# A change to a kernel

A Trainium2 kernel in Tile for eight cores. Each change is traced through the code before it is run; then its result is given, and at the end why.

## The inputs

From the reference program:

~~~python
kernel_name = 'mk_adaln_d1_jaxref_r4_19d30b'
~~~

The reference program's inputs, by name, type and shape, before any split over the cores:

~~~text
L0_attn_x: bfloat16 [1, 4096, 256]
L0_attn_W_attn: bfloat16 [256, 768]
L0_attn_W_proj: bfloat16 [256, 256]
L0_ffn_W: bfloat16 [256, 256]
L0_ffn_b: bfloat16 [256]
L0_ffn_lora_down: bfloat16 [4, 100]
L0_ffn_lora_up: bfloat16 [50, 4]
L0_ffn_down_aux: bfloat16 [100, 256]
L0_ffn_up_aux: bfloat16 [256, 50]
L0_c: bfloat16 [1, 256]
L0_wmod: bfloat16 [256, 1536]
~~~

## The kernel

This version passes the check below.

~~~python
import math
import numpy as np
import concourse.bass as bass
import concourse.tile as tile
from concourse import mybir
from concourse.kernels.custom_comms.mesh import tile_mesh_allgather_device, tile_mesh_alltoall_device
ENG = mybir.EngineType
F32 = mybir.dt.float32
BF = mybir.dt.bfloat16
I32 = mybir.dt.int32
AF = mybir.ActivationFunctionType
OP = mybir.AluOpType
AX = mybir.AxisListType
GROUPS = [list(range(8))]
T, C, HD = 4096, 256, 16
NB = T // 128
NC = T // 512
SCALE = 0.25
SHIFT_RAW = 60.0 / SCALE
DEN_LIMIT = 1.0e37
def input_shard_spec():
    return {}
def kernel(tc: tile.TileContext, ins: dict, outs: list) -> None:
    nc = tc.nc
    out = outs[0]
    x = ins["L0_attn_x"]
    pid = nc.partition_id()
    import contextlib
    with contextlib.ExitStack() as es:
        const = es.enter_context(tc.tile_pool(name="const", bufs=1))
        big = es.enter_context(tc.tile_pool(name="big", bufs=1))
        work = es.enter_context(tc.tile_pool(name="work", bufs=3))
        ppool = es.enter_context(tc.tile_pool(name="ppool", bufs=8))
        pdpool = es.enter_context(tc.tile_pool(name="pdpool", bufs=6))
        jpool = es.enter_context(tc.tile_pool(name="jpool", bufs=6))
        spool = es.enter_context(tc.tile_pool(name="spsum", bufs=3, space=bass.MemoryType.PSUM))
        apool = es.enter_context(tc.tile_pool(name="apsum", bufs=1, space=bass.MemoryType.PSUM))
        prep = es.enter_context(tc.tile_pool(name="prep", bufs=1, space=bass.MemoryType.PSUM))
        early = [True]
        def prep_tile(shape, dt=F32, big_bank=True):
            if early[0] and big_bank:
                return spool.tile(shape, dt, tag="S", name="prep")
            return prep.tile(shape, dt, tag="prep", name="prep")
        LASTP = 2
        ORDER = [7, 6, 1, 0, 3, 2, 5, 4]
        xl = const.tile([128, 5, C], BF, name="xl")
        for b0, b1 in ((0, 2), (2, 5)):
            nc.sync.dma_start(out=xl[:, b0:b1, :],
                              in_=x[0].rearrange("(b p) c -> p b c", p=128)[:, NB - 5 + b0:NB - 5 + b1, :])
        ccol = const.tile([128, 2], BF, name="ccol")
        nc.scalar.dma_start(out=ccol[:], in_=ins["L0_c"][0, :].rearrange("(k p) -> p k", p=128))
        xres = const.tile([128, 4, C], BF, name="xres")
        xrv = x[0].rearrange("(a r j) c -> j r a c", a=4, r=8)
        wmod = const.tile([128, 2, 1536], BF, name="wmod")
        wmv = ins["L0_wmod"].rearrange("(k p) n -> p k n", p=128)
        wl = const.tile([128, 2, 3, 32], BF, name="wl")
        wav = ins["L0_attn_W_attn"].rearrange("(k p) (t r c) -> p k t r c", p=128, t=3, r=8)
        nc.scalar.dma_start(out=wmod[:, :, 0:512], in_=wmv[:, :, 0:512])
        nc.scalar.preload_act_table_set("natural_log_exp_and_others")
        nc.sync.dma_start(out=xres[:, 0:1, :], in_=xrv[:, bass.ds(pid, 1), 0, :])
        for k in range(2):
            nc.sync.dma_start(out=wl[:, k], in_=wav[:, k, :, bass.ds(pid, 1), :].rearrange("p t r c -> p t (r c)"))
        nc.sync.dma_start(out=xres[:, 1:4, :], in_=xrv[:, bass.ds(pid, 1), 1:4, :].rearrange("j r a c -> j (r a) c"))
        nc.sync.dma_start(out=wmod[:, :, 512:1536], in_=wmv[:, :, 512:1536])
        wp = const.tile([32, 8, C], BF, name="wp")
        nc.sync.dma_start(out=wp[:], in_=ins["L0_attn_W_proj"].rearrange("(r p) c -> p r c", p=32))
        wf = const.tile([128, 2, C], BF, name="wf")
        nc.sync.dma_start(out=wf[:], in_=ins["L0_ffn_W"].rearrange("(k p) c -> p k c", p=128))
        ld = const.tile([4, 100], BF, name="ld")
        nc.sync.dma_start(out=ld[:], in_=ins["L0_ffn_lora_down"][:, :])
        lu = const.tile([50, 4], BF, name="lu")
        nc.sync.dma_start(out=lu[:], in_=ins["L0_ffn_lora_up"][:, :])
        da = const.tile([100, C], BF, name="da")
        nc.sync.dma_start(out=da[:], in_=ins["L0_ffn_down_aux"][:, :])
        ua = const.tile([128, 2, 50], BF, name="ua")
        nc.sync.dma_start(out=ua[:], in_=ins["L0_ffn_up_aux"].rearrange("(k p) c -> p k c", p=128))
        bB = const.tile([128, C], BF, name="bB")
        nc.sync.dma_start(out=bB[:], in_=ins["L0_ffn_b"].rearrange("(o c) -> o c", o=1).broadcast_to((128, C)))
        ident = const.tile([128, 128], BF, name="ident")
        minm = const.tile([128, 128], BF, name="minm")
        mneg = const.tile([128, 128], BF, name="mneg")
        onesh = const.tile([128, 2, 32], BF, name="onesh")
        kbias = const.tile([128, 1], F32, name="kbias")
        krow = const.tile([128, 2], F32, name="krow")
        dt_tile = const.tile([128, 640], BF, name="dt")
        mp = [const.tile([128, 4, 64], BF, name=f"mp{i}") for i in range(2)]
        vp = big.tile([128, NB, 64], BF, name="vp")
        dd = const.tile([128, 640], F32, name="dd")
        eps = const.tile([128, 1], F32, name="eps")
        XF = C + 2
        og = [const.tile([128, XF], BF, name=f"og{i}") for i in range(4)]
        E = [big.tile([128, 8, XF], BF, name=f"E{i}") for i in range(4)]
        wkq = const.tile([128, 2, 128], BF, name="wkq")
        wk, wq = wkq[:, :, 0:64], wkq[:, :, 64:128]
        hl = const.tile([128, 4, 2, 128], BF, name="hl")
        hT = [big.tile([128, 8, 2, 128], BF, name=f"hT{i}") for i in range(4)]
        KT = big.tile([128, T], BF, name="KT")
        dmax = const.tile([128, NC], F32, name="dmax")
        modc = const.tile([128, 4, 2], F32, name="modc")
        QZ = [big.tile([128, T], BF, name=f"QZ{h}") for h in range(2)]
        hL = const.tile([128, 2, 5, 128], BF, name="hL")
        s3 = const.tile([128, 2, 3], BF, name="s3")
        sa_, ca_, sb_, cb_ = 0, 1, 2, 3
        def pool_constants_1():
            nc.gpsimd.memset(ident[:], 1.0)
            nc.gpsimd.affine_select(out=ident[:], in_=ident[:], pattern=[[-1, 128]], compare_op=OP.is_equal,
                                    fill=0.0, base=0, channel_multiplier=1)
            nc.gpsimd.memset(krow[:], 0.0)
            nc.gpsimd.affine_select(out=krow[:], in_=krow[:], pattern=[[-32, 2]], compare_op=OP.not_equal,
                                    fill=1.0, base=-16, channel_multiplier=1)
            nc.gpsimd.iota(dd[:], pattern=[[1, 640]], base=-15, channel_multiplier=-1,
                           allow_small_or_imprecise_dtypes=True)
        def pool_constants_2():
            nc.gpsimd.memset(minm[:], 3.3e38)
            nc.gpsimd.affine_select(out=minm[:], in_=minm[:], pattern=[[1, 128]], compare_op=OP.is_ge,
                                    fill=0.0, base=0, channel_multiplier=-1)
            nc.gpsimd.memset(mneg[:], 0.0)
            nc.gpsimd.affine_select(out=mneg[:], in_=mneg[:], pattern=[[-1, 128]], compare_op=OP.is_ge,
                                    fill=-1.0e30, base=0, channel_multiplier=1)
            nc.gpsimd.memset(onesh[:], 0.0)
            nc.gpsimd.memset(onesh[:, 0, 0:16], 1.0)
            nc.gpsimd.memset(onesh[:, 1, 16:32], 1.0)
        def decay_weights():
            u = const.tile([128, 640], F32, name="du")
            nc.vector.tensor_scalar(u[:], dd[:], 1e-12, 496.0, op0=OP.max, op1=OP.min)
            nc.scalar.activation(u[:], u[:], AF.Ln, scale=1.0 / 496.0)
            yield
            nc.scalar.activation(u[:], u[:], AF.Exp, scale=1.0 / math.e)
            yield
            nc.vector.tensor_scalar(u[:], u[:], -1.0, 1.0, op0=OP.mult, op1=OP.add)
            nc.vector.scalar_tensor_tensor(dt_tile[:], dd[:], 496.0, u[:], op0=OP.is_lt, op1=OP.mult)
            yield
        def silu_parts():
            sg = const.tile([128, 2], F32, name="sg")
            nc.scalar.activation(sg[:], ccol[:], AF.Exp, scale=-1.0)
            nc.scalar.activation(sg[:], sg[:], AF.Ln, bias=1.0)
            nc.scalar.activation(sg[:], sg[:], AF.Exp, scale=-1.0)
            sl = const.tile([128, 2], F32, name="sl")
            nc.gpsimd.tensor_tensor(sl[:], sg[:], ccol[:], op=OP.mult)
            res = const.tile([128, 2], F32, name="res")
            nc.gpsimd.tensor_copy(s3[:, :, 0], sl[:])
            nc.gpsimd.tensor_tensor(res[:], sl[:], s3[:, :, 0], op=OP.subtract)
            nc.gpsimd.tensor_copy(s3[:, :, 1], res[:])
            nc.gpsimd.tensor_tensor(res[:], res[:], s3[:, :, 1], op=OP.subtract)
            nc.gpsimd.tensor_copy(s3[:, :, 2], res[:])
        def mod_columns(vs, slot):
            modp = prep_tile([128, 4, 3], big_bank=False)
            for vi, v in enumerate(vs):
                for cc in range(2):
                    for k in range(2):
                        nc.tensor.matmul(modp[:, 2 * vi + cc, :],
                                         wmod[:, k, 256 * v + 128 * cc:256 * v + 128 * cc + 128],
                                         s3[:, k, :], start=(k == 0), stop=(k == 1))
            yield
            nc.vector.reduce_sum(modc[:, slot:slot + 2, :].rearrange("p a b -> p (a b)"), modp[:], axis=AX.X)
            nc.vector.tensor_scalar(modc[:, slot + 1, :], modc[:, slot + 1, :], 1.0, None, op0=OP.add)
            yield
        def qk_weights():
            for k in range(2):
                for t, w in ((0, wq), (1, wk)):
                    nc.gpsimd.tensor_copy(w[:, k, :].rearrange("p (h d) -> p h d", h=2)[:, :, 0:16],
                                          wl[:, k, t, :].rearrange("p (h d) -> p h d", h=2))
        def rstd_of(var_ap, n):
            v = work.tile([128, n], F32, tag="nv", name="nv")
            nc.scalar.activation(v[:], var_ap, AF.Ln, bias=eps[:])
            nc.scalar.activation(v[:], v[:], AF.Exp, scale=-0.5)
            return v
        def ln_tiles(n, name):
            return (const.tile([128, n, 6], F32, name=name + "s"), const.tile([128, n, 2], F32, name=name + "m"),
                    const.tile([128, n], F32, name=name + "r"))
        def ln_rstd(mv, rs):
            nc.scalar.activation(rs[:], mv[:, :, 1], AF.Ln, bias=eps[:])
            nc.scalar.activation(rs[:], rs[:], AF.Exp, scale=-0.5)
        def ln_norm(src, mv, rs, n, engines, name):
            xn = const.tile([128, n, C], BF, name=name + "n")
            if "s" in engines or "p" in engines:
                nmr = const.tile([128, n], F32, name=name + "b")
                nc.vector.scalar_tensor_tensor(nmr[:], mv[:, :, 0], -1.0, rs[:], op0=OP.mult, op1=OP.mult)
            for a in range(n):
                if engines[a] == "v":
                    nc.vector.tensor_scalar(xn[:, a, :], src[:, a, :], mv[:, a, 0:1], rs[:, a:a + 1],
                                            op0=OP.subtract, op1=OP.mult)
                elif engines[a] == "s":
                    nc.scalar.activation(xn[:, a, :], src[:, a, :], AF.Identity, bias=nmr[:, a:a + 1],
                                         scale=rs[:, a:a + 1])
                else:
                    nc.gpsimd.tensor_scalar(xn[:, a, :], src[:, a, :], rs[:, a:a + 1], nmr[:, a:a + 1],
                                            op0=OP.mult, op1=OP.add)
            return xn
        def ln_mod(dst, xn, n, engines):
            tps = [prep_tile([128, n, 128], BF) for _ in range(2)]
            for k in range(2):
                for a in range(n):
                    nc.tensor.transpose(tps[k][:, a, :], xn[:, a, 128 * k:128 * k + 128], ident[:])
            for k in range(2):
                if engines[k] == "s":
                    nc.scalar.activation(dst[k], tps[k][:], AF.Identity,
                                         bias=modc[:, sa_, k:k + 1], scale=modc[:, ca_, k:k + 1])
                else:
                    nc.vector.tensor_scalar(dst[k], tps[k][:], modc[:, ca_, k:k + 1], modc[:, sa_, k:k + 1],
                                            op0=OP.mult, op1=OP.add)
        def h_gather(p):
            tile_mesh_allgather_device(tc, hT[p][:], hl[:, p], "R p k f -> S p R k f", replica_groups=GROUPS)
        def hslice(c, k):
            if c == NC - 1:
                return hL[:, k, 1:5, :]
            return hT[c // 2][:, 4 * (c % 2):4 * (c % 2) + 4, k, :]
        def four(t, c):
            return t[:, 512 * c:512 * c + 512].rearrange("p (a j) -> p a j", a=4)
        def project(w, c, psum, last=True):
            for k in range(2):
                nc.tensor.matmul(psum[:], w[:, k, :], hslice(c, k), start=(k == 0), stop=(k == 1 and last))
        def kq_stage(c, eng="v"):
            kp = prep_tile([128, 4, 128])
            project(wkq, c, kp)
            yield
            if eng == "s":
                nc.scalar.activation(four(KT, c), kp[:], AF.Identity, bias=kbias[:])
            else:
                nc.vector.tensor_scalar(four(KT, c), kp[:], kbias[:], None, op0=OP.add)
            for h in range(2):
                nc.sync.dma_start(out=QZ[h][32 * h:32 * h + 32, 512 * c:512 * c + 512],
                                  in_=KT[64 + 32 * h:96 + 32 * h, 512 * c:512 * c + 512])
            yield
        def v_stage(p):
            v_ = prep_tile([128, 8, 32])
            for a in range(8):
                for k in range(2):
                    nc.tensor.matmul(v_[:, a, :], hT[p][:, a, k, :], wl[:, k, 2, :], start=(k == 0), stop=(k == 1))
            yield
            nc.vector.tensor_copy(vp[:, 8 * p:8 * p + 8, :].rearrange("p a (h d) -> p a h d", h=4)[:, :, 0:4:3, :],
                                  v_[:].rearrange("p a (h d) -> p a h d", h=2))
            yield
        def put_max(c, mx, h, shift):
            nc.vector.tensor_scalar(mp[c % 2][:, :, 32 * h + 16], mx[:, :, h], -1.0, -shift, op0=OP.mult, op1=OP.add)
        def sample_max(c):
            mx = work.tile([128, 4, 2], F32, tag="mx", name="mx")
            for h in range(2):
                sp = prep_tile([128, 4, 128])
                for a2 in range(4):
                    a = 4 * c + a2
                    kb = max(a - 1, 0)
                    nc.tensor.matmul(sp[:, a2, :], QZ[h][:, 128 * a:128 * a + 128],
                                     KT[:, 128 * kb:128 * kb + 128], start=True, stop=(a != 0))
                    if a == 0:
                        nc.tensor.matmul(sp[:, a2, :], ident[:], mneg[:], start=False, stop=True)
                yield
                nc.vector.reduce_max(mx[:, :, h], sp[:], axis=AX.X)
                put_max(c, mx, h, SHIFT_RAW)
                yield
        def place_max(c):
            qp = prep_tile([64, 4, 128])
            for a in range(4):
                nc.tensor.matmul(qp[:, a, :], mp[c % 2][:, a, :], ident[:], start=True, stop=True)
            yield
            mr = work.tile([64, 512], BF, tag="mr", name="mr")
            nc.vector.tensor_copy(mr[:].rearrange("p (a j) -> p a j", a=4), qp[:])
            for h in range(2):
                r = 32 * h + 16
                nc.sync.dma_start(out=QZ[h][r:r + 1, 512 * c:512 * c + 512], in_=mr[r:r + 1, :])
            yield
        def place_full(c, qps):
            for h in range(2):
                for a in range(4):
                    nc.tensor.matmul(qps[h][:, a, :], mp[c % 2][:, a, 32 * h:32 * h + 32], ident[:],
                                     start=False, stop=(a == 3))
            nc.scalar.copy(four(QZ[0], c)[0:32], qps[0][:])
            nc.vector.tensor_copy(four(QZ[1], c)[32:64], qps[1][:])
        def project_heads(c):
            qps = [prep_tile([32, 4, 128]), prep_tile([32, 4, 128], big_bank=False)]
            for h in range(2):
                project(wq[:, :, 32 * h:32 * h + 32], c, qps[h], last=False)
            return qps
        def prep_q(c):
            yield from sample_max(c)
            yield from place_max(c)
        zeros = const.tile([128, 512], BF, name="zeros")
        nc.vector.memset(zeros[:], 0.0)
        def keep_warm(n):
            w_ = prep_tile([128, 512], big_bank=False)
            for _ in range(n):
                nc.tensor.matmul(w_[:], zeros[:, 0:128], zeros[:], start=True, stop=True)
        def run(gen):
            for _ in gen:
                pass
        class Tile_:
            pass
        def attention(chunks, bg, on_chunk_end, mask_first=False):
            tl = []
            tail_c = list(chunks)[-1]
            for c in chunks:
                first = len(tl)
                far = 512 * (c - 1)
                nr = (far + 1023) // 1024
                for kr in range(nr):
                    for a, h in [(a, h) for a in range(4) for h in range(2)]:
                        t = Tile_()
                        t.far, t.c, t.a, t.h, t.kr = True, c, a, h, kr
                        t.k0, t.w = 1024 * kr, min(1024, far - 1024 * kr)
                        t.dve_sum = c >= 4 and len(tl) % 2 == 0
                        t.den, t.y = [], []
                        t.needs = [("k", kk) for kk in range(2 * kr, 2 * kr + t.w // 512)]
                        tl.append(t)
                d = 4 * c
                units = [[(b, 0, 512, 0)] for b in range(max(d - 4, 0), d + 1)]
                units += [[(d + 1, 128, 384, 0), (d + 3, 384, 128, 384)], [(d + 2, 256, 256, 0)]]
                if c == tail_c:
                    units = units[-3:] + units[-4::-1]
                nden = [0] * 4
                near = []
                for u in units:
                    t = Tile_()
                    t.far, t.c, t.u = False, c, u
                    t.w = sum(x_[2] for x_ in u)
                    t.needs = [("k", b // 4) for (b, _, _, _) in u]
                    t.vneeds = [("v", b // 8) for (b, _, _, _) in u]
                    t.den, t.y = [], []
                    for h in range(2):
                        for (b, q0, w, col) in u:
                            off = 512 * c + q0 - 128 * b
                            wb = max(0, min(w, 640 - off))
                            for i in range(w // 128):
                                sb = q0 // 128 + i
                                t.den.append([sb, h, col + 128 * i, nden[sb] == 0, False])
                                nden[sb] += 1
                            for i in range(wb // 128):
                                t.y.append([q0 // 128 + i, h, col + 128 * i, b, False, False])
                    near.append(t)
                seen = set()
                for t in reversed(near):
                    if nr and c != tail_c:
                        break
                    for es_ in (t.y, t.den):
                        for e in reversed(es_):
                            if e[0] not in seen:
                                seen.add(e[0])
                                e[-1] = True
                far_tiles = tl[first:]
                del tl[first:]
                nf, nn = len(far_tiles), len(near)
                taken = 0
                for i in range(nn + 1):
                    lead = nf // 2 if c == NC - 1 else nf // (nn + 1)
                    upto = nf if i == nn else min(nf, lead + i * (nf - lead) // (nn - 3 if c == tail_c else nn))
                    tl += far_tiles[taken:upto]
                    taken = upto
                    if i < nn:
                        tl.append(near[i])
                for i, t in enumerate(tl[first:]):
                    t.first, t.last, t.nr = i == 0, i == len(tl) - first - 1, nr
                    t.sums = nr > 0 and t is far_tiles[-1]
                    t.closes = t.sums and c != tail_c
                    t.adds = nr > 0 and c == tail_c and t is near[-3]
            n = len(tl)
            accs, dps, dhl = {}, {}, {}
            def qk(t):
                t.S = spool.tile([128, 2, 512], F32, tag="S", name="S")
                if t.far:
                    q = slice(512 * t.c + 128 * t.a, 512 * t.c + 128 * t.a + 128)
                    for i in range(t.w // 512):
                        nc.tensor.matmul(t.S[:, i, :], QZ[t.h][:, q], KT[:, t.k0 + 512 * i:t.k0 + 512 * i + 512],
                                         start=True, stop=True)
                else:
                    for (b, q0, w, col) in t.u:
                        mask = mask_first and b >= 4 * t.c
                        for h in range(2):
                            nc.tensor.matmul(t.S[:, h, col:col + w], KT[:, 128 * b:128 * b + 128],
                                             QZ[h][:, 512 * t.c + q0:512 * t.c + q0 + w], start=True, stop=not mask)
                            if mask:
                                nc.tensor.matmul(t.S[:, h, col:col + 128], mneg[:], ident[:], start=False, stop=True)
            def exp(t):
                if t.far:
                    if t.c not in dps:
                        dps[t.c] = work.tile([128, 4, 2, 3], F32, tag="dps", name="dps")
                    t.junk = jpool.tile([128, 1024], BF, tag="junk", name="junk")
                    src = t.S[:, 0:t.w // 512, :].rearrange("p a b -> p (a b)")
                    if t.dve_sum:
                        nc.scalar.activation(t.junk[:, 0:t.w], src, AF.Exp, scale=SCALE)
                    else:
                        nc.scalar.activation(t.junk[:, 0:t.w], src, AF.Exp, scale=SCALE,
                                             accum_out=dps[t.c][:, t.a, t.h, t.kr:t.kr + 1])
                else:
                    t.P = ppool.tile([128, 2, 512], BF, tag="P", name="P")
                    nc.scalar.activation(t.P[:, :, 0:t.w], t.S[:, :, 0:t.w], AF.Exp, scale=SCALE)
            def row_sum(t):
                nc.vector.tensor_scalar(t.junk[:, 0:t.w], t.junk[:, 0:t.w], 1.0, 0.0, op0=OP.mult, op1=OP.add,
                                        accum_out=dps[t.c][:, t.a, t.h, t.kr:t.kr + 1])
            def select(t):
                for (b, q0, w, col) in t.u:
                    if b >= 4 * t.c:
                        nc.vector.tensor_tensor(t.P[:, :, col:col + 128], t.P[:, :, col:col + 128],
                                                minm[:].unsqueeze(1).broadcast_to((128, 2, 128)), op=OP.min)
            def decay(t):
                t.PD = pdpool.tile([128, 2, 512], BF, tag="PD", name="PD")
                for (b, q0, w, col) in t.u:
                    off = 512 * t.c + q0 - 128 * b
                    wb = max(0, min(w, 640 - off))
                    nc.vector.tensor_tensor(t.PD[:, :, col:col + wb], t.P[:, :, col:col + wb],
                                            dt_tile[:, off:off + wb].unsqueeze(1).broadcast_to((128, 2, wb)), op=OP.mult)
            def far_sums(t):
                ds8 = work.tile([128, 8], F32, tag="ds8", name="ds8")
                nc.vector.reduce_sum(ds8[:], dps[t.c][:, :, :, 0:t.nr].rearrange("p a h n -> p (a h) n"), axis=AX.X)
                nc.vector.tensor_scalar(ds8[:], ds8[:], 3.0e38, None, op0=OP.min)
                hl2 = work.tile([128, 2, 8, 16], BF, tag="hl2", name="hl2")
                dsb = ds8[:].unsqueeze(2).broadcast_to((128, 8, 16))
                nc.vector.tensor_copy(hl2[:, 0], dsb)
                nc.vector.tensor_tensor(hl2[:, 1], dsb, hl2[:, 0], op=OP.subtract)
                dhl[t.c] = hl2
            def den(t):
                fresh = t.c not in accs
                if fresh:
                    accs[t.c] = apool.tile([128, 2, 128], F32, tag="acc", name="acc")
                acc = accs[t.c]
                for (sb, h, col, st, sp) in t.den:
                    nc.tensor.matmul(acc[32 * sb:32 * sb + 32, 0, :], onesh[:, h, :], t.P[:, h, col:col + 128],
                                     start=st, stop=sp)
            def far_den(t, stop):
                for i in range(2):
                    for sb in range(4):
                        nc.tensor.matmul(accs[t.c][32 * sb:32 * sb + 32, 0, :],
                                         dhl[t.c][:, i, 2 * sb:2 * sb + 2, :].rearrange("p h d -> p (h d)"), ident[:],
                                         start=False, stop=stop and i == 1)
            def yv(t):
                for (sb, h, col, b, st, sp) in t.y:
                    nc.tensor.matmul(accs[t.c][32 * sb:32 * sb + 32, 1, :], vp[:, b, 32 * h:32 * h + 32],
                                     t.PD[:, h, col:col + 128], start=st, stop=sp)
            def finish(c, stages):
                acc = accs[c]
                if c == tail_c:
                    rc = work.tile([128, 128], F32, tag="rc", name="rc")
                    nc.vector.reciprocal(rc[:], acc[:, 0, :])
                    for i in range(4):
                        nc.vector.tensor_tensor(Y[c // 2][:, 4 * (c % 2) + i, :], acc[32 * i:32 * i + 32, 1, :],
                                                rc[32 * i:32 * i + 32, :], op=OP.mult)
                    nc.vector.reduce_sum(dmax[:, c:c + 1], acc[:, 0, :], axis=AX.X)
                    on_chunk_end(c)
                    yield
                    return
                rc = work.tile([128, 128], F32, tag="rc", name="rc")
                if c not in (0, 1, ORDER[1]):
                    nc.vector.reciprocal(rc[:], acc[:, 0, :])
                    yield
                    for i in range(4):
                        nc.vector.tensor_tensor(Y[c // 2][:, 4 * (c % 2) + i, :], acc[32 * i:32 * i + 32, 1, :],
                                                rc[32 * i:32 * i + 32, :], op=OP.mult)
                    nc.vector.reduce_sum(dmax[:, c:c + 1], acc[:, 0, :], axis=AX.X)
                    on_chunk_end(c)
                    yield
                    return
                ds = work.tile([128, 128], F32, tag="ds", name="ds")
                ys = work.tile([128, 128], F32, tag="ys", name="ys")
                rc = work.tile([128, 128], F32, tag="rc", name="rc")
                nc.vector.tensor_copy(ds[:], acc[:, 0, :])
                nc.vector.tensor_copy(ys[:], acc[:, 1, :])
                yield
                nc.vector.reciprocal(rc[:], ds[:])
                yield
                for i in range(4):
                    nc.vector.tensor_tensor(Y[c // 2][:, 4 * (c % 2) + i, :], ys[32 * i:32 * i + 32, :],
                                            rc[32 * i:32 * i + 32, :], op=OP.mult)
                nc.vector.reduce_sum(dmax[:, c:c + 1], ds[:], axis=AX.X)
                on_chunk_end(c)
                yield
            LA = 2
            fin = []
            credit = 0.0
            for t in range(-LA, n + 4):
                if 0 <= t < n:
                    exp(tl[t])
                if 0 <= t + LA < n:
                    tn = tl[t + LA]
                    if tn.first:
                        bg.need(("q", tn.c))
                    for k_ in tn.needs:
                        bg.need(k_)
                    qk(tn)
                if 0 <= t - 1 < n:
                    if tl[t - 1].far and tl[t - 1].dve_sum:
                        row_sum(tl[t - 1])
                    if tl[t - 1].sums:
                        far_sums(tl[t - 1])
                    if not tl[t - 1].far:
                        select(tl[t - 1])
                        decay(tl[t - 1])
                if fin:
                    if next(fin[0], 1):
                        fin.pop(0)
                if 0 <= t - 3 < n:
                    tn = tl[t - 3]
                    if not tn.far:
                        for k_ in tn.vneeds:
                            bg.need(k_)
                        if tn.adds:
                            far_den(tn, False)
                        den(tn)
                        yv(tn)
                    if tn.last:
                        if tn.closes:
                            far_den(tn, True)
                        while fin:
                            for _ in fin.pop(0):
                                pass
                        fin.append(finish(tn.c, 0))
                        next(fin[0])
                bg.tick()
                if not fin:
                    if t < 4:
                        pass
                    elif t < n:
                        credit += tl[t].w * 1.15e-3 if tl[t].far else 0.6
                    else:
                        credit += 1.0
                    while credit >= 1:
                        bg.step()
                        credit -= 1
            while fin:
                for _ in fin.pop(0):
                    pass
        class Background:
            def __init__(self):
                self.q = []
                self.waiting = []
            def later(self, gen, steps):
                self.waiting.append([gen, steps])
            def tick(self):
                for w in list(self.waiting):
                    w[1] -= 1
                    if w[1] <= 0:
                        self.waiting.remove(w)
                        self.add(w[0])
            def add(self, gen, key=None):
                self.q.append((gen, key))
            def step(self):
                if self.q:
                    try:
                        next(self.q[0][0])
                    except StopIteration:
                        self.q.pop(0)
                        self.step()
            def need(self, key):
                while any(k == key for _, k in self.q):
                    self.step()
            def drain(self):
                while self.q or self.waiting:
                    self.tick()
                    self.step()
        def true_max_chunk(c):
            q_ = prep_tile([64, 4, 128])
            project(wq, c, q_)
            qt = work.tile([64, 512], BF, tag="qt", name="qt")
            nc.vector.tensor_copy(qt[:].rearrange("p (a j) -> p a j", a=4), q_[:])
            mx = work.tile([128, 4, 2], F32, tag="mx", name="mx")
            for a2 in range(4):
                a = 4 * c + a2
                nk = (a + 1) * 128
                for h in range(2):
                    parts = work.tile([128, 8], F32, tag="parts", name="parts")
                    g = 32 * h
                    nch = (nk + 511) // 512
                    for i in range(nch):
                        w = min(512, nk - 512 * i)
                        sp = prep_tile([128, 512])
                        lastp = i == nch - 1
                        nc.tensor.matmul(sp[:, 0:w], qt[g:g + 32, 128 * a2:128 * a2 + 128],
                                         KT[g:g + 32, 512 * i:512 * i + w], start=True, stop=not lastp)
                        if lastp:
                            nc.tensor.matmul(sp[:, w - 128:w], ident[:], mneg[:], start=False, stop=True)
                        nc.vector.reduce_max(parts[:, i:i + 1], sp[:, 0:w], axis=AX.X)
                    nc.vector.reduce_max(mx[:, a2, h:h + 1], parts[:, 0:nch], axis=AX.X)
            for h in range(2):
                put_max(c, mx, h, 0.0)
            place_full(c, project_heads(c))
        Y = [big.tile([32, 8, 128], BF, name=f"Y{p}") for p in range(4)]
        YR = [big.tile([32, 8, 128], BF, name=f"YR{p}") for p in range(4)]
        gB = const.tile([128, 2, C], F32, name="gB")
        wpg = const.tile([32, 8, C], BF, name="wpg")
        biasB = const.tile([128, C], F32, name="biasB")
        weT = const.tile([128, 2, C], BF, name="weT")
        def weights():
            for gi, v in enumerate((2, 5)):
                gp = prep_tile([128, C])
                n = 0
                for k in range(2):
                    for t in range(3):
                        nc.tensor.matmul(gp[:], s3[:, k, t:t + 1].broadcast_to((128, 128)),
                                         wmod[:, k, 256 * v:256 * v + 256], start=(n == 0), stop=(n == 5))
                        n += 1
                yield
                sgn = work.tile([128, C], F32, tag="sgn", name="sgn")
                ab = work.tile([128, C], F32, tag="ab", name="ab")
                nc.vector.tensor_scalar(sgn[:], gp[:], 0.0, 2.0, op0=OP.is_ge, op1=OP.mult)
                nc.vector.tensor_scalar(sgn[:], sgn[:], -1.0, None, op0=OP.add)
                nc.vector.tensor_tensor(ab[:], gp[:], sgn[:], op=OP.mult)
                nc.vector.scalar_tensor_tensor(gB[:, gi, :], ab[:], 0.25, sgn[:], op0=OP.max, op1=OP.mult)
                yield
            yield from mod_columns((3, 4), sb_)
            nc.vector.tensor_tensor(biasB[:], bB[:], gB[:, 1, :], op=OP.mult)
            for r in range(0, 8, 2):
                nc.gpsimd.tensor_tensor(wpg[:, r:r + 2, :], wp[:, r:r + 2, :],
                                        gB[0:32, 0:1, :].broadcast_to((32, 2, C)), op=OP.mult)
            yield
            ldT = const.tile([100, 4], BF, name="ldT")
            luT = const.tile([4, 50], BF, name="luT")
            uaT = const.tile([50, C], BF, name="uaT")
            t_ = prep_tile([128, 320], BF)
            nc.tensor.transpose(t_[0:100, 256:260], ld[:], ident[0:4, 0:4])
            nc.tensor.transpose(t_[0:4, 264:314], lu[:], ident[0:50, 0:50])
            for k in range(2):
                nc.tensor.transpose(t_[0:50, 128 * k:128 * k + 128], ua[:, k, :], ident[:])
            yield
            nc.vector.tensor_copy(ldT[:], t_[0:100, 256:260])
            nc.vector.tensor_copy(luT[:], t_[0:4, 264:314])
            nc.vector.tensor_copy(uaT[:], t_[0:50, 0:256])
            yield
            t1p = prep_tile([4, C])
            nc.tensor.matmul(t1p[:], ldT[:], da[:], start=True, stop=True)
            yield
            t1 = const.tile([4, C], BF, name="t1")
            nc.vector.tensor_copy(t1[:], t1p[:])
            yield
            t2p = prep_tile([50, C])
            nc.tensor.matmul(t2p[:], luT[:], t1[:], start=True, stop=True)
            yield
            t2 = const.tile([50, C], BF, name="t2")
            nc.vector.tensor_copy(t2[:], t2p[:])
            yield
            wps = prep_tile([128, 2, C])
            for k in range(2):
                nc.tensor.matmul(wps[:, k, :], t2[:, 128 * k:128 * k + 128], uaT[:], start=True, stop=False)
                for k2 in range(2):
                    nc.tensor.matmul(wps[:, k, 128 * k2:128 * k2 + 128], wf[:, k2, 128 * k:128 * k + 128], ident[:],
                                     start=False, stop=(k2 == 1))
            yield
            nc.vector.tensor_tensor(weT[:], wps[:], gB[:, 1:2, :].broadcast_to((128, 2, C)), op=OP.mult)
            yield
        def flag_column():
            bad = work.tile([128, NC], F32, tag="bad", name="bad")
            nc.vector.tensor_scalar(bad[:], dmax[:], DEN_LIMIT, None, op0=OP.is_le)
            nc.vector.tensor_scalar(bad[:], bad[:], -1.0, 1.0, op0=OP.mult, op1=OP.add)
            nc.vector.reduce_max(og[LASTP][:, C:C + 1], bad[:], axis=AX.X)
        def exchange(p):
            tile_mesh_alltoall_device(tc, YR[p][:], Y[p][:], replica_groups=GROUPS)
        def epilogue(p):
            xp = prep_tile([128, C])
            nc.tensor.matmul(xp[:], ident[:], xres[:, p, :], start=True, stop=False)
            for r in range(8):
                nc.tensor.matmul(xp[:], YR[p][:, r, :], wpg[:, r, :], start=False, stop=(r == 7))
                if r == 3:
                    yield
            yield
            st = work.tile([128, 6], F32, tag="st2", name="st2")
            mv = work.tile([128, 2], F32, tag="mv2", name="mv2")
            nc.vector.bn_stats(st[:], xp[:])
            nc.vector.bn_aggr(mv[:], st[:])
            yield
            rs = rstd_of(mv[:, 1:2], 1)
            yield
            xn = work.tile([128, C], BF, tag="xn2", name="xn2")
            if p == LASTP:
                nmr = work.tile([128, 1], F32, tag="nmr2", name="nmr2")
                nc.vector.scalar_tensor_tensor(nmr[:], mv[:, 0:1], -1.0, rs[:], op0=OP.mult, op1=OP.mult)
                nc.vector.tensor_scalar(xn[:, 0:128], xp[:, 0:128], mv[:, 0:1], rs[:], op0=OP.subtract, op1=OP.mult)
                nc.scalar.activation(xn[:, 128:256], xp[:, 128:256], AF.Identity, bias=nmr[:], scale=rs[:])
            else:
                nc.vector.tensor_scalar(xn[:], xp[:], mv[:, 0:1], rs[:], op0=OP.subtract, op1=OP.mult)
            if p != LASTP:
                x1b = work.tile([128, C], F32, tag="x1b", name="x1b")
                nc.vector.tensor_tensor(x1b[:], xp[:], biasB[:], op=OP.add)
            yield
            tp = prep_tile([128, 2, 128], BF)
            for cc in range(2):
                nc.tensor.transpose(tp[:, cc, :], xn[:, 128 * cc:128 * cc + 128], ident[:])
            yield
            h2 = work.tile([128, 2, 128], BF, tag="h2", name="h2")
            for cc in range(2):
                if p == LASTP and cc == 1:
                    nc.scalar.activation(h2[:, cc, :], tp[:, cc, :], AF.Identity, bias=modc[:, sb_, cc:cc + 1],
                                         scale=modc[:, cb_, cc:cc + 1])
                else:
                    nc.vector.tensor_scalar(h2[:, cc, :], tp[:, cc, :], modc[:, cb_, cc:cc + 1],
                                            modc[:, sb_, cc:cc + 1], op0=OP.mult, op1=OP.add)
            if p == LASTP:
                x1b = work.tile([128, C], F32, tag="x1b", name="x1b")
                nc.vector.tensor_tensor(x1b[:], xp[:], biasB[:], op=OP.add)
            yield
            fo = prep_tile([128, C])
            for cc in range(2):
                nc.tensor.matmul(fo[:], h2[:, cc, :], weT[:, cc, :], start=(cc == 0), stop=(cc == 1))
            yield
            nc.vector.tensor_tensor(og[p][:, 0:C], fo[:], x1b[:], op=OP.add)
            yield
        ov = out[0].rearrange("(a r j) c -> j r a c", a=4, r=8)
        def gather(p):
            w = XF if p == LASTP else C
            tile_mesh_allgather_device(tc, E[p][:, :, 0:w], og[p][:, 0:w], "R p f -> S p R f", replica_groups=GROUPS)
            nc.sync.dma_start(out=ov[:, 0:4, p, :], in_=E[p][:, 0:4, 0:C])
            nc.sync.dma_start(out=ov[:, 4:8, p, :], in_=E[p][:, 4:8, 0:C])
        def piece(p):
            yield from epilogue(p)
            gather(p)
        nc.vector.memset(eps[:], 1e-5)
        nc.gpsimd.memset(wkq[:], 0.0)
        for t in [m_[:] for m_ in mp] + [four(t_, NC - 1) for t_ in QZ] + [KT[64:128, T - 640:T]]:
            nc.vector.memset(t, 0.0)
        for t in og:
            nc.vector.memset(t[:, C:XF], 0.0)
        bg = Background()
        with tc.manual_schedule(engines={ENG.PE, ENG.Activation, ENG.DVE, ENG.Pool}):
            pool_constants_1()
            dw = decay_weights()
            next(dw)
            stl, mvl, rsl = ln_tiles(5, "ll")
            st0, mv0, rs0 = ln_tiles(1, "l0")
            st1, mv1, rs1 = ln_tiles(3, "l1")
            for a in range(4):
                nc.vector.bn_stats(stl[:, a, :], xl[:, a, :])
            nc.vector.bn_stats(st0[:, 0, :], xres[:, 0, :])
            nc.vector.bn_stats(stl[:, 4, :], xl[:, 4, :])
            nc.vector.bn_aggr(mv0[:, 0, :], st0[:, 0, :])
            for a in range(5):
                nc.vector.bn_aggr(mvl[:, a, :], stl[:, a, :])
            silu_parts()
            next(dw)
            qk_weights()
            ln_rstd(mv0, rs0)
            ln_rstd(mvl, rsl)
            mod = mod_columns((0, 1), sa_)
            keep_warm(11)
            next(mod)
            xn0 = ln_norm(xres[:, 0:1, :], mv0, rs0, 1, "v", "l0")
            run(mod)
            xnl = ln_norm(xl, mvl, rsl, 5, "vvvps", "ll")
            pool_constants_2()
            for c in (0, 1):
                for t in QZ:
                    nc.gpsimd.memset(four(t, c), 0.0)
            ln_mod([hl[:, 0:1, k, :] for k in range(2)], xn0, 1, "sv")
            keep_warm(3)
            h_gather(0)
            ln_mod([hL[:, k] for k in range(2)], xnl, 5, "sv")
            nc.vector.reduce_sum(kbias[:], krow[:], axis=AX.X)
            q_ = prep_tile([64, 4, 128], big_bank=False)
            for k in (1, 0):
                nc.tensor.matmul(q_[:], wq[:, k, :], hslice(7, k), start=(k == 1), stop=(k == 0))
            q7 = const.tile([64, 512], BF, name="q7")
            nc.vector.tensor_copy(q7[:].rearrange("p (a j) -> p a j", a=4), q_[:])
            kp = prep_tile([64, 2, 512])
            for k in range(2):
                nc.tensor.matmul(kp[:, 0, :], wk[:, k, :], hL[:, k, 0:4, :], start=(k == 0), stop=(k == 1))
            for k in range(2):
                nc.tensor.matmul(kp[:, 1, 0:128], wk[:, k, :], hL[:, k, 4, :], start=(k == 0), stop=(k == 1))
            nc.scalar.activation(KT[0:64, T - 640:T - 128], kp[:, 0, :], AF.Identity, bias=kbias[0:64])
            nc.scalar.activation(KT[0:64, T - 128:T], kp[:, 1, 0:128], AF.Identity, bias=kbias[0:64])
            q_ = prep_tile([64, 4, 128], big_bank=False)
            project(wq, 7, q_, last=False)
            for a in range(3):
                nc.vector.bn_stats(st1[:, a, :], xres[:, 1 + a, :])
            for a in range(3):
                nc.vector.bn_aggr(mv1[:, a, :], st1[:, a, :])
            ln_rstd(mv1, rs1)
            mx = const.tile([128, 4, 2], F32, name="mx7")
            sp = prep_tile([128, 2, 4, 128])
            for h in range(2):
                for a2 in range(4):
                    a = 28 + a2
                    nc.tensor.matmul(sp[:, h, a2, :], q7[32 * h:32 * h + 32, 128 * a2:128 * a2 + 128],
                                     KT[32 * h:32 * h + 32, 128 * a - 128:128 * a], start=True, stop=True)
            xn1 = ln_norm(xres[:, 1:4, :], mv1, rs1, 3, "sss", "l1")
            for h in range(2):
                nc.vector.reduce_max(mx[:, :, h], sp[:, h], axis=AX.X)
                put_max(7, mx, h, SHIFT_RAW)
            k0, k1 = kq_stage(0, "s"), kq_stage(1)
            next(k0)
            next(k1)
            for a in range(4):
                nc.tensor.matmul(q_[:, a, :], mp[1][:, a, :], ident[:], start=False, stop=(a == 3))
            run(k0)
            for h in range(2):
                nc.scalar.copy(four(QZ[h], 7)[32 * h:32 * h + 32], q_[32 * h:32 * h + 32])
            run(k1)
            ln_mod([hl[:, 1:4, k, :] for k in range(2)], xn1, 3, "vv")
            for p in (1, 2, 3):
                h_gather(p)
            for c in (2, 3, 4, 5, 6):
                for t in QZ:
                    nc.gpsimd.memset(four(t, c), 0.0)
            nc.gpsimd.memset(vp[:], 0.0)
            early[0] = False
            bg.add(kq_stage(2), ("k", 2))
            bg.add(kq_stage(3), ("k", 3))
            bg.add(dw, ("v", 3))
            bg.add(kq_stage(4), ("k", 4))
            bg.add(kq_stage(5), ("k", 5))
            bg.add(kq_stage(6), ("k", 6))
            bg.add(v_stage(3), ("v", 3))
            bg.add(prep_q(6), ("q", 6))
            bg.add(v_stage(2), ("v", 2))
            bg.add(weights())
            for c in ORDER[2:]:
                bg.add(prep_q(c), ("q", c))
                if c == 1:
                    bg.add(v_stage(0), ("v", 0))
                if c == 3:
                    bg.add(v_stage(1), ("v", 1))
            def on_end(c):
                if c % 2 == 0:
                    exchange(c // 2)
                    if c // 2 == LASTP:
                        flag_column()
                    if c // 2 != LASTP:
                        bg.later(piece(c // 2), 6)
            attention(ORDER, bg, on_end)
            print("left", len(bg.q))
            bg.drain()
            early[0] = True
            keep_warm(9)
            for _ in epilogue(LASTP):
                pass
            gather(LASTP)
        fl = const.tile([128, 1], BF, name="fl")
        nc.vector.reduce_max(fl[:], E[LASTP][:, :, C], axis=AX.X)
        fp = prep_tile([1, 1])
        nc.tensor.matmul(fp[:], fl[:], onesh[:, 0, 0:1], start=True, stop=True)
        flag = const.tile([1, 1], I32, name="flag")
        nc.vector.tensor_copy(flag[:], fp[:])
        fv = nc.values_load(flag[0:1, 0:1], min_val=0, max_val=128)
        with tc.If(fv > 0):
            early[0] = True
            for c in range(NC):
                true_max_chunk(c)
            early[0] = False
            attention(ORDER, Background(), lambda c: None, mask_first=True)
            for p in range(4):
                exchange(p)
                for _ in epilogue(p):
                    pass
                gather(p)
~~~

## The check

Each version is built for the chip and then run in the instruction-level simulator with its race detector on. The run must end, and the outputs must be finite and agree with the reference within bounds. A version can fail by a data race, a semaphore race, a deadlock, NaN or inf, wrong values, a read of memory that it has not written, or a refusal by the build. The simulator fills memory that was never written with NaN and refuses most reads of bytes that still belong to an earlier tile. Tile gives a tile its slot at its first write; tiles of one tag take their slots in the order in which the code first writes them, while other ready work may be reordered; a deadlock over slots is found when the kernel is built.

## Change 1, to the kernel above

~~~diff
--- before.py
+++ after.py
@@ -171,7 +171,7 @@
         def ln_rstd(mv, rs):
             nc.scalar.activation(rs[:], mv[:, :, 1], AF.Ln, bias=eps[:])
             nc.scalar.activation(rs[:], rs[:], AF.Exp, scale=-0.5)
-        def ln_norm(src, mv, rs, n, engines, name):
+        def ln_norm(src, mv, rs, n, engines, name, between=iter(())):
             xn = const.tile([128, n, C], BF, name=name + "n")
             if "s" in engines or "p" in engines:
                 nmr = const.tile([128, n], F32, name=name + "b")
@@ -186,6 +186,7 @@
                 else:
                     nc.gpsimd.tensor_scalar(xn[:, a, :], src[:, a, :], rs[:, a:a + 1], nmr[:, a:a + 1],
                                             op0=OP.mult, op1=OP.add)
+                next(between, None)
             return xn
         def ln_mod(dst, xn, n, engines):
             tps = [prep_tile([128, n, 128], BF) for _ in range(2)]
@@ -719,6 +720,7 @@
             nc.vector.bn_aggr(mv0[:, 0, :], st0[:, 0, :])
             for a in range(5):
                 nc.vector.bn_aggr(mvl[:, a, :], stl[:, a, :])
+            nc.vector.reduce_sum(kbias[:], krow[:], axis=AX.X)
             silu_parts()
             next(dw)
             qk_weights()
@@ -728,20 +730,16 @@
             keep_warm(11)
             next(mod)
             xn0 = ln_norm(xres[:, 0:1, :], mv0, rs0, 1, "v", "l0")
-            run(mod)
-            xnl = ln_norm(xl, mvl, rsl, 5, "vvvps", "ll")
-            pool_constants_2()
-            for c in (0, 1):
-                for t in QZ:
-                    nc.gpsimd.memset(four(t, c), 0.0)
+            xnl = ln_norm(xl, mvl, rsl, 5, "vvvps", "ll", mod)
             ln_mod([hl[:, 0:1, k, :] for k in range(2)], xn0, 1, "sv")
             keep_warm(3)
             h_gather(0)
+            for a in range(2):
+                nc.vector.bn_stats(st1[:, a, :], xres[:, 1 + a, :])
             ln_mod([hL[:, k] for k in range(2)], xnl, 5, "sv")
-            nc.vector.reduce_sum(kbias[:], krow[:], axis=AX.X)
             q_ = prep_tile([64, 4, 128], big_bank=False)
-            for k in (1, 0):
-                nc.tensor.matmul(q_[:], wq[:, k, :], hslice(7, k), start=(k == 1), stop=(k == 0))
+            for k in range(2):
+                nc.tensor.matmul(q_[:], wq[:, k, :], hslice(7, k), start=(k == 0), stop=(k == 1))
             q7 = const.tile([64, 512], BF, name="q7")
             nc.vector.tensor_copy(q7[:].rearrange("p (a j) -> p a j", a=4), q_[:])
             kp = prep_tile([64, 2, 512])
@@ -750,35 +748,38 @@
             for k in range(2):
                 nc.tensor.matmul(kp[:, 1, 0:128], wk[:, k, :], hL[:, k, 4, :], start=(k == 0), stop=(k == 1))
             nc.scalar.activation(KT[0:64, T - 640:T - 128], kp[:, 0, :], AF.Identity, bias=kbias[0:64])
-            nc.scalar.activation(KT[0:64, T - 128:T], kp[:, 1, 0:128], AF.Identity, bias=kbias[0:64])
-            q_ = prep_tile([64, 4, 128], big_bank=False)
-            project(wq, 7, q_, last=False)
-            for a in range(3):
-                nc.vector.bn_stats(st1[:, a, :], xres[:, 1 + a, :])
-            for a in range(3):
-                nc.vector.bn_aggr(mv1[:, a, :], st1[:, a, :])
-            ln_rstd(mv1, rs1)
+            nc.vector.bn_stats(st1[:, 2, :], xres[:, 3, :])
             mx = const.tile([128, 4, 2], F32, name="mx7")
-            sp = prep_tile([128, 2, 4, 128])
+            sp = prep_tile([128, 2, 4, 64])
             for h in range(2):
                 for a2 in range(4):
                     a = 28 + a2
                     nc.tensor.matmul(sp[:, h, a2, :], q7[32 * h:32 * h + 32, 128 * a2:128 * a2 + 128],
-                                     KT[32 * h:32 * h + 32, 128 * a - 128:128 * a], start=True, stop=True)
-            xn1 = ln_norm(xres[:, 1:4, :], mv1, rs1, 3, "sss", "l1")
+                                     KT[32 * h:32 * h + 32, 128 * a - 64:128 * a], start=True, stop=True)
+            qps = project_heads(7)
+            for a in range(3):
+                nc.vector.bn_aggr(mv1[:, a, :], st1[:, a, :])
             for h in range(2):
                 nc.vector.reduce_max(mx[:, :, h], sp[:, h], axis=AX.X)
                 put_max(7, mx, h, SHIFT_RAW)
-            k0, k1 = kq_stage(0, "s"), kq_stage(1)
+            ln_rstd(mv1, rs1)
+            k0, k1 = kq_stage(0, "s"), kq_stage(1, "s")
             next(k0)
             next(k1)
-            for a in range(4):
-                nc.tensor.matmul(q_[:, a, :], mp[1][:, a, :], ident[:], start=False, stop=(a == 3))
+            xn1 = ln_norm(xres[:, 1:4, :], mv1, rs1, 3, "ppp", "l1")
+            for h in range(2):
+                for a in range(4):
+                    nc.tensor.matmul(qps[h][:, a, :], mp[1][:, a, 32 * h:32 * h + 32], ident[:],
+                                     start=False, stop=(a == 3))
+                nc.vector.tensor_copy(four(QZ[h], 7)[32 * h:32 * h + 32], qps[h][:])
             run(k0)
-            for h in range(2):
-                nc.scalar.copy(four(QZ[h], 7)[32 * h:32 * h + 32], q_[32 * h:32 * h + 32])
             run(k1)
+            nc.scalar.activation(KT[0:64, T - 128:T], kp[:, 1, 0:128], AF.Identity, bias=kbias[0:64])
             ln_mod([hl[:, 1:4, k, :] for k in range(2)], xn1, 3, "vv")
+            pool_constants_2()
+            for c in (0, 1):
+                for t in QZ:
+                    nc.gpsimd.memset(four(t, c), 0.0)
             for p in (1, 2, 3):
                 h_gather(p)
             for c in (2, 3, 4, 5, 6):
@@ -810,7 +811,6 @@
                     if c // 2 != LASTP:
                         bg.later(piece(c // 2), 6)
             attention(ORDER, bg, on_end)
-            print("left", len(bg.q))
             bg.drain()
             early[0] = True
             keep_warm(9)
~~~

### Trace

1. The hunks, in order.
   - `ln_norm` gains `between` and calls `next(between, None)` after each slice.
   - `kbias` is reduced from `krow` earlier on DVE.
   - `run(mod)` is dropped, and `mod` goes into the `ll` normalisation.
   - `pool_constants_2()` and the `QZ` memsets for chunks 0 and 1 leave their early place.
   - Two `bn_stats` on `st1` move ahead of the `hL` modulation, and the third moves after the first `KT` activation.
   - The k order of the q7 matmuls changes.
   - The `KT[0:64, T-128:T]` activation is deferred past `run(k1)`.
   - `sp` shrinks from `[128, 2, 4, 128]` to `[128, 2, 4, 64]`.
   - `project_heads(7)` takes one "S" slot and the "prep" bank.
   - `k1` evacuates on ScalarE, and `xn1` uses GpSimd.
   - The constants and the chunk 0 and 1 memsets return after `run(k1)`.
   - A print goes.

2. Does `modc` still precede its readers? The first `next(mod)` issues the matmuls. In the `ll` loop, slice a=0 triggers the second `next`, which issues `reduce_sum` and the `+1`. Slice a=1 ends the generator, and later calls return None. The first `ln_mod` follows in code, so `modc` slots 0 and 1 are written. The "prep" bank of `modp` is released before `keep_warm(3)` writes it. The default `iter(())` is empty for the other calls. This closes.

3. Is `krow` ready for the early `reduce_sum(kbias...)`? `pool_constants_1()` writes all of `krow` first, and the dependency is tracked. `st1` reads `xres[:, 1:4]`, loaded by DMA earlier in code. All three `bn_stats` precede the `bn_aggr` loop. `q_` accumulates k=0 with start and k=1 with stop, which is a proper group. These close.

4. Is `xn1` on GpSimd legal? "ppp" reads `xres`, `rs1` and `nmr`, all in SBUF, and writes SBUF `xn`. `nmr` is made because "p" is in the string. This closes.

5. PSUM slots of tag "S" (three slots, two banks each). After the two `ln_mod` calls come `kp`, `sp`, `qps[0]`, `k0`, `k1`. `kp` is now held until the deferred activation, and `qps[0]` until its copy. `sp` frees after the two `reduce_max`, so `k0` can take that slot. `k1` then finds `kp`, `qps[0]` and `k0` live. Can one of them free without `k1`? `k0`'s activation on ScalarE comes before `k1`'s in code and needs only `k0`'s matmuls and `kbias`. Its slot therefore frees, and `k1`'s matmuls proceed after it. With slots taken from a free pool there is no cycle.

6. Geometry of `sp`. Before, each h took 4·128·4 = 2048 bytes, so h=0 filled the first bank of the slot and h=1 the second. Now each h takes 4·64·4 = 1024 bytes: h=0 is bytes 0–1023 and h=1 is bytes 1024–2047. Both are in one bank, on all 128 output partitions.

7. Which rows of the array do these matmuls use? The operands are `q7[32 * h:32 * h + 32, ...]` and `KT[32 * h:32 * h + 32, ...]`. At h=0 the contraction is on partitions 0–31, row tile 0; at h=1 it is on 32–63, row tile 32.
   - First trip, h=0 a2=0: a=28, `KT` columns 3520–3583, bytes 0–255.
   - Last of h=0, a2=3: a=31, columns 3904–3967, bytes 768–1023.
   - Next, h=1 a2=0: row tile 32, bytes 1024–1279 of the same bank.
   - Last, h=1 a2=3: bytes 1792–2047.
   The highest column, 3967, is below T-128 = 3968, so the deferred activation is not needed here.

8. Does anything order the h=0 writes against the h=1 writes? They are eight consecutive TensorE instructions on one tile, with no other engine's result between them. The Trainium skill's PSUM page states that different row tiles may not access one PSUM bank at the same time and that software must synchronise them. It measured error 1004 at four or more fp32 columns per matmul, and here there are 64. The skill's TensorE page says matmuls on distinct row groups run concurrently, starting about 4 ns apart. Tile leaves two TensorE instructions in queue order only, which is insufficient across row tiles. The columns are disjoint, but the collision goes by bank and quadrant. The pair (h=0, a2=3) and (h=1, a2=0) is unguarded, so this is a bank conflict.

9. Do other matmuls form such a pair? `project_heads(7)` contracts over 128 partitions and puts its two heads in separate tiles. In `epilogue`, K=128 is followed by K=32 matmuls all starting at row 0. The transposes in `weights` all start at row 0 too. `true_max_chunk` uses row tiles 0 and 32 but allocates a fresh `sp` per matmul group. The new `sp` is the only disjoint-row pair in one bank.

10. Do the moved memsets meet other writers of `QZ` chunks 0 and 1? `run(k0)` and `run(k1)` issue `nc.sync.dma_start(out=QZ[h][32 * h:32 * h + 32, 512 * c:...])` for c=0 and c=1. The memsets `nc.gpsimd.memset(four(t, c), 0.0)` follow in code and cover all 128 partitions. Tile orders the write after the write, so the projected queries become zero. Chunks 2 to 6 are cleared before their background `kq_stage`, so only 0 and 1 suffer.

11. What do zero queries give? `sample_max` sees 0, and `place_max` then writes only rows 16 and 48. Every score is about -240, so each exponential is about e^-60 and the softmax is uniform for 1024 of 4096 rows. The result is finite and no overflow flag rises. The values are wrong, by an amount that depends on the inputs' score spread.

12. Are the other moved constants in time? `minm`, `mneg` and `onesh` are first used in `attention` and the background stages, after `pool_constants_2()`. The deferred `KT` columns are written before attention too. These close.

13. Weighing: two faults stand. The bank conflict of step 8 lies in the prologue, is met first, and is independent of data. The erased queries of steps 10 and 11 would show only in the final comparison. The forecast is a PSUM bank conflict between the two heads' sample matmuls, with wrong values as the second possibility.

Verdict before the run: it fails with a data race (chance of passing: 4 in 100).

### Result

The version failed with a data race.

~~~text
concourse.bass_interp.WorkerRaceCondition: Worker process crashed during simulation: 1 (exit code 1), 2 (exit code 1), 3 (exit code 1), 4 (exit code 1), 5 (exit code 1), 6 (exit code 1), 7 (exit code 1), 8 (exit code 1)
Worker 1 raised bass_rust.PsumBankConflict: PSUM bank conflict (core 0): PE WRITE(prep_349) and the earlier PE WRITE(prep_349) both use PSUM bank 2, partitions 0-31, and nothing orders them: the earlier instruction is PE instruction #88 and engine PE is only synchronized with PE instructions through #80. PSUM collision: two Tensor Engine matmuls from different row tiles (stationary operands at SBUF partitions 0 and 32, tiling mode 32x128) write the same PSUM bank quadrant (partitions 0-127 and 0-127) without ordering. The PE array runs different row tiles of one tiling mode concurrently; on tr [cut]
Prior Instruction I-353 :  PE Matmult out=[dt.float32@prep_349_set+192:[[512, 128], [1, 64]]] in=[dt.bfloat16@KT_183_set+3904:[[4096, 32], [1, 64]], dt.bfloat16@q7_339_set+384:[[512, 32], [1, 128]]] start_tensor_calc=True stop_tensor_calc=True tile_size=(32, 128) tile_position=(0, 0) ldweights=False  layer=timed_kernel
Current Instruction I-354 :  PE Matmult out=[dt.float32@prep_349_set+256:[[512, 128], [1, 64]]] in=[dt.bfloat16@KT_183_set+134592:[[4096, 32], [1, 64]], dt.bfloat16@q7_339_set+16384:[[512, 32], [1, 128]]] start_tensor_calc=True stop_tensor_calc=True tile_size=(32, 128) tile_position=(32, 0) ldweights=False  layer=timed_kernel
Prior Instruction Traceback:
File "kernel.py", line 757, in kernel
nc.tensor.matmul(sp[:, h, a2, :], q7[32 * h:32 * h + 32, 128 * a2:128 * a2 + 128],
~~~

## Trying a fix

Step 8 found it: I-353 ends head 0 at offset 192, I-354 opens head 1 at 256, one bank, row tiles 0 and 32. Each head needs its own bank. Step 10's `QZ` memsets, a second fault, must precede `run(k0)`. The message is cut after "on tr".

~~~diff
--- before.py
+++ after.py
@@ -751,9 +751,9 @@
             nc.vector.bn_stats(st1[:, 2, :], xres[:, 3, :])
             mx = const.tile([128, 4, 2], F32, name="mx7")
-            sp = prep_tile([128, 2, 4, 64])
+            sp = prep_tile([128, 2, 4, 128])
             for h in range(2):
                 for a2 in range(4):
                     a = 28 + a2
-                    nc.tensor.matmul(sp[:, h, a2, :], q7[32 * h:32 * h + 32, 128 * a2:128 * a2 + 128],
+                    nc.tensor.matmul(sp[:, h, a2, 0:64], q7[32 * h:32 * h + 32, 128 * a2:128 * a2 + 128],
                                      KT[32 * h:32 * h + 32, 128 * a - 64:128 * a], start=True, stop=True)
             qps = project_heads(7)
@@ -761,5 +761,5 @@
                 nc.vector.bn_aggr(mv1[:, a, :], st1[:, a, :])
             for h in range(2):
-                nc.vector.reduce_max(mx[:, :, h], sp[:, h], axis=AX.X)
+                nc.vector.reduce_max(mx[:, :, h], sp[:, h, :, 0:64], axis=AX.X)
                 put_max(7, mx, h, SHIFT_RAW)
             ln_rstd(mv1, rs1)
@@ -768,4 +768,7 @@
             next(k1)
             xn1 = ln_norm(xres[:, 1:4, :], mv1, rs1, 3, "ppp", "l1")
+            for c in (0, 1):
+                for t in QZ:
+                    nc.gpsimd.memset(four(t, c), 0.0)
             for h in range(2):
                 for a in range(4):
@@ -778,7 +781,4 @@
             ln_mod([hl[:, 1:4, k, :] for k in range(2)], xn1, 3, "vv")
             pool_constants_2()
-            for c in (0, 1):
-                for t in QZ:
-                    nc.gpsimd.memset(four(t, c), 0.0)
             for p in (1, 2, 3):
                 h_gather(p)
~~~

Head 0 fills the first 2048 bytes of the two-bank slot, head 1 the second, and both maxima read only the 64 written columns of each block. The slot count is unchanged, and the failing version already built with it. The memsets now precede the query DMAs and follow `xn1` on Pool. Remaining risks are the sampled maximum over 64 keys, which may cost accuracy, and another fault later in the reordered prologue. A pass is likely. Chance of passing: 85 in 100.

The patched version passed the check.

The pass confirms the two edits together: each head's sample scores have a bank of their own, and the `QZ` clears precede the query DMAs. It tests neither hunk alone, so the harm from the late memsets is not proven by a run, nor was the patched version run on a chip. This is a cure. It gives up the smaller `sp` and the late clears; the 64-key sample and the late `pool_constants_2()` stay.

## Why change 1 failed

The deciding rule stands in the message and in the Trainium skill's PSUM page: different row tiles of one tiling mode may not write one bank quadrant unordered. Before the change, the stride of `[128, 2, 4, 128]` gave each head a bank of its own, and that was the only protection. A chip is harmed too: the page measured error 1004 at four or more columns, and here there are 64.

The trace in hindsight. The forecast before the first run was right, and steps 6 to 8 decided it. The build reached the simulator, which bears out step 5's finding that there is no slot cycle. Step 10's order, the chunk 0 and 1 memsets issued after `run(k0)` and `run(k1)`, holds in the code, but the failing run stopped earlier, so step 11's effect on the values was never observed. The patched version lacks that fault: its memsets stand after `xn1` and before `run(k0)`, and the late loop is removed.

To carry over. When a PSUM tile shared by matmuls whose stationary operands start at different partitions is made smaller, recount the byte stride between the groups: below 2048 bytes, two row tiles can land in one bank with only queue order between them.
